# A change to a kernel

A Trainium2 kernel in raw Bass. Each change is traced through the code before it is run; then its result is given, and at the end why.

## The inputs

The reference program's inputs, by name, type and shape:

~~~text
L0_attn_x: float32 [8, 512, 128]
L0_attn_Wq: float32 [128, 128]
L0_attn_Wk: float32 [128, 128]
L0_attn_Wv: float32 [128, 128]
L0_attn_Wo: float32 [128, 128]
L0_attn_bo: float32 [128]
L0_attn_denom_bias: float32 [1, 16, 1, 1]
L0_ffn_Wg: float32 [128, 8]
L0_ffn_W1: float32 [8, 128, 512]
L0_ffn_b1: float32 [8, 512]
L0_ffn_W2: float32 [8, 512, 128]
L0_ffn_b2: float32 [8, 128]
L1_attn_Wq: float32 [128, 128]
L1_attn_Wk: float32 [128, 128]
L1_attn_Wo: float32 [128, 128]
L1_attn_U_b: float32 [128, 32]
L1_attn_V_b: float32 [128, 32]
L1_attn_W_b: float32 [128, 32]
L1_attn_bias_b: float32 [128]
L1_attn_U_t: float32 [128, 32]
L1_attn_V_t: float32 [128, 32]
L1_attn_W_t: float32 [128, 32]
L1_attn_X_t: float32 [128, 32]
L1_attn_bias_t: float32 [128]
L1_attn_alpha: float32 []
L1_ffn_centroids: float32 [8, 128]
L1_ffn_ln_g: float32 [128]
L1_ffn_ln_b: float32 [128]
L1_ffn_w1: float32 [8, 128, 512]
L1_ffn_b1: float32 [8, 512]
L1_ffn_w2: float32 [8, 512, 128]
L1_ffn_b2: float32 [8, 128]
~~~

## The kernel

This version passes the check below. Parts that the changes do not touch are left out, as marked.

~~~python
import concourse.bass as bass
from concourse import mybir
from contextlib import ExitStack
def sequence_stack_kernel(nc, I, out):
    f32 = mybir.dt.float32
    bf16 = mybir.dt.bfloat16
    i32 = mybir.dt.int32
    u32 = mybir.dt.uint32
    ALU = mybir.AluOpType
    ACT = mybir.ActivationFunctionType
    AX = mybir.AxisListType
    Cp = ACT.Copy
    B, S, D = 8, 512, 128
    P = 128
    T = S // P
    H, HD = 16, 8
    E, F = 8, 512
    FC = F // P
    R = 32
    NT = B * T
    CAP = B * S // E
    PARTS = 3
    MROW = 96
    SCALE = float(HD) ** -0.5
    EPS = 1e-5
    QUADS = H // 4
    UNITS = 10
    UB = QUADS * UNITS
    Q_PART = [0, 0, 1, 1, 0, 2]
    K_PART = [0, 1, 0, 1, 2, 0]
    HH = H // 2
    MCOLS = P // HH
    STRIDE = B * S + P
    TILES = 2 * B * S // P + E
    DUMP = E * STRIDE
    WAYS = 16
    DIGITS = [20, 16, 12, 8, 4, 0]
    ROUNDS = 2 * len(DIGITS) - 1
    ROW = 2 * D + 1
    ctx = ExitStack()
    with ctx:
        def sb(name, shape, dt=f32):
            return ctx.enter_context(nc.sbuf_tensor(name, shape, dt))
        def sem(name):
            return ctx.enter_context(nc.semaphore("s_" + name))
        def later(b):
            return not (isinstance(b, int) and b == 0)
        def spread_count(n, buf):
            return 12 * 16 // 2 * (n - buf) + 12 * 16
# ... lines 50 to 53 left out
        before = sb("before", [P, P], bf16)
# ... lines 55 to 88 left out
        POS = sb("POS", [P, NT, 2])
        GATE = sb("GATE", [P, NT, 2])
# ... lines 91 to 102 left out
        def at(n, shape, dt=f32):
# ... lines 104 to 116 left out
        QP = [at("QP", [H, S], bf16) for i in range(2)]
        KP = [at("KP", [H, S], bf16) for i in range(2)]
        PR = at("PR", [2, UNITS, S])
# ... lines 120 to 124 left out
        NM = [sb(f"NM{i}", [P, T, MCOLS, HH], bf16) for i in range(2)]
        NMT = [sb(f"NMT{i}", [PARTS * HH, S], bf16) for i in range(2)]
        mrest = sb("mrest", [P, T, HH])
        M = sb("M", [P, T, H])
        Vaug = [sb(f"Vaug{i}", [P, T, H, 32]) for i in range(2)]
        OT = [sb(f"OT{i}", [P, S]) for i in range(2)]
# ... lines 131 to 147 left out
        XS = [at("XS", [D]) for i in range(2)]
        XST = [at("XST", [P]) for i in range(2)]
        W1C = [at("W1C", [F]) for i in range(2)]
        HT = [at("HT", [F]) for i in range(2)]
        YS = [at("YS", [D]) for i in range(2)]
# ... lines 153 to 168 left out
        XN = at("XN", [NT, ROW])
        y_at = place[0]
        Y = [[at("Y", [T, D]) for j in range(2)] for i in range(2)]
# ... lines 172 to 175 left out
        GB = sb("GB", [P, T, 2])
# ... lines 177 to 215 left out
        XR = [at("XR", [T, ROW]) for i in range(4)]
        XET = at("XET", [S])
        assert place[0] <= 5700
        place[0] = y_at + 7000
        HE = at("HE", [FC, S])
        OE = [at("OE", [T, D]) for i in range(2)]
        bank = [ctx.enter_context(nc.psum_tensor(f"bank{i}", [P, S], f32)) for i in range(8)]
        bA, bB, bC = bank[5], bank[6], bank[7]
        q_dram = nc.dram_tensor("q_dram", (PARTS, P, S), bf16, kind="Internal").ap()
        k_dram = nc.dram_tensor("k_dram", (PARTS, P, S), bf16, kind="Internal").ap()
        m_dram = nc.dram_tensor("m_dram", (2, PARTS * HH, S), bf16, kind="Internal").ap()
        x1_dram = nc.dram_tensor("x1_dram", (B, P, T, D), f32, kind="Internal").ap()
        xs_dram = nc.dram_tensor("xs_dram", (E * STRIDE, D), f32, kind="Internal").ap()
        ys_dram = nc.dram_tensor("ys_dram", (TILES * P, D), f32, kind="Internal").ap()
        sc_dram = nc.dram_tensor("sc_dram", (B, E, S), f32, kind="Internal").ap()
        xe_dram = nc.dram_tensor("xe_dram", (B * S, ROW), f32, kind="Internal").ap()
        names = ("x1save x1load first const rows uready weff weffc init init_act qk r1 q1 q2 q3 v vready sa mx nm nmt nmtc mspill st ex pv ocopy "
                 "ntr nrm attt atc wo x1 x1t x1tc lg gd ge ohr rk posr xT xtok xres var rstd "
                 "xs_t xs_c h w1c hg y ys xload ystore table pads posc pcopy gath x3 x3c n3c mixed x2t x2tc ab g yl n3 n3t n3tc sc scc "
                 "asn tot scst kload dconst keys rep hiread loread turned turnedt rk3 rk3m pos3 wload stageB stageC xeload xet xetc he heg ye yes yestore yg fin store posw cleared w2free scat scatE gpos").split()
        s = {n: sem(n) for n in names}
        rearr = [[sem(f"rearr{hf}_{buf}") for buf in range(2)] for hf in range(2)]
        mrow = [sem("mrow0"), sem("mrow1")]
        scat = [sem(f"scat{buf}") for buf in range(2)]
        x1save = [sem(f"x1save{buf}") for buf in range(2)]
        xload, ystore, x1load, gath, oscat, scst = ([sem(f"{n}{buf}") for buf in range(2)]
                                                            for n in ("xload", "ystore", "x1load", "gath", "oscat", "scst"))
        xeload = [sem(f"xeload{buf}") for buf in range(4)]
        spill = [sem(f"spill{i}") for i in range(PARTS)]
        dch, pch = sem("dve_chain"), sem("pool_chain")
        first_loads = [(wq0, "wq0"), (wk0, "wk0"), (wv0, "wv0"), (identb, "identb"), (mask_a, "mask_a"), (mask_t, "mask_t")]
        loads = [(expdb, "denom_bias"), (identf, "identf"), (before, "before"),
# ... lines 248 to 256 left out
        ROWS = ("bo0", "denom_bias", "lng", "lnb")
        block = ctx.enter_context(nc.Block())
        @block.sync
        def _(sp):
            def load_xT(b, buf):
                sp.dma_start(xT[buf], I["xT"][b, :, :]).then_inc(s["xT"], 16)
            load_xT(0, 0)
            for t, n in first_loads:
                sp.dma_start(t[:], I[n]).then_inc(s["first"], 16)
            sp.wait_ge(s["xT"], 16)
            load_xT(1, 1)
            def load_constants():
                for t, n in loads:
                    sp.dma_start(t[:], I[n].partition_broadcast(P) if n in ROWS else I[n]).then_inc(s["const"], 16)
                for dst, n in small:
                    sp.dma_start(dst, I[n]).then_inc(s["const"], 16)
            def spill_parts(n):
                for part in range(PARTS):
                    sp.wait_ge(s[("q1", "q2", "q3")[part]], 2 * n + 2)
                    sp.dma_start(q_dram[part], qparts[part]).then_inc(spill[part], 16)
                    sp.dma_start(k_dram[part], kparts[part]).then_inc(spill[part], 16)
            def spread(n, hf, buf):
                for part in range(PARTS):
                    if hf == 0:
                        sp.wait_ge(spill[part], 32 * n + 32)
                    for dst, src, order in ((QP[buf], q_dram, Q_PART), (KP[buf], k_dram, K_PART)):
                        for g in range(6):
                            if order[g] == part:
                                sp.dma_start(dst[g * HD:(g + 1) * HD, hf * HH:(hf + 1) * HH, :],
                                             src[part].rearrange("(f h d) n -> f d h n", f=2, d=HD)[hf]).then_inc(rearr[hf][buf], 16)
            def max_rows(n, hf, buf):
                sp.wait_ge(s["nmtc"], 2 * n + hf + 1)
                sp.dma_start(m_dram[hf], NMT[hf][:]).then_inc(s["mspill"], 16)
                sp.wait_ge(s["mspill"], 32 * n + 16 * hf + 16)
                sp.dma_start(QP[buf][MROW:MROW + PARTS, hf * HH:(hf + 1) * HH, :],
                             m_dram[hf].rearrange("(q h) n -> q h n", q=PARTS)).then_inc(mrow[hf], 16)
            def spill_wait_reads(n, buf):
                for hf in range(2):
                    sp.wait_ge(rearr[hf][buf], spread_count(n, buf))
            sp.wait_ge(s["rows"], 1)
            spill_parts(0)
            spread(0, 0, 0)
            spread(0, 1, 0)
            load_constants()
            spill_wait_reads(0, 0)
            spill_parts(1)
            spread(1, 0, 1)
            spread(1, 1, 1)
            max_rows(0, 0, 0)
            def step(b, buf, prev=True, nxt=True):
                if nxt:
                    sp.wait_ge(s["v"], b + 1)
                    load_xT((b + 2) % B, buf)
                max_rows(b, 1, buf)
                if prev:
                    if not (isinstance(b, int) and b == 1):
                        sp.wait_ge(s["x1"], b - 1)
                    sp.dma_start(xres[:], I["x"][b - 1, :, :].rearrange("(t p) d -> p t d", p=P)).then_inc(s["xtok"], 16)
                if nxt:
                    spill_wait_reads(b + 1, 1 - buf)
                    spill_parts(b + 2)
                    sp.wait_ge(s["st"], UB * b + UB // 2)
                    spread(b + 2, 0, buf)
                    max_rows(b + 1, 0, 1 - buf)
                    sp.wait_ge(s["st"], UB * b + UB)
                    spread(b + 2, 1, buf)
            def save_x1(n, buf):
                sp.wait_ge(s["x1"], n + 1)
                sp.dma_start(x1_dram[n, :, :, :], Xb[buf][:]).then_inc(x1save[buf], 16)
            step(0, 0, prev=False)
            with sp.Fori(0, 3) as i:
# ... lines 328 to 342 left out
            sp.wait_ge(s["pads"], 16 * E)
            def load_slots(j, buf, first=False):
                if not first:
                    sp.wait_ge(s["xs_t"], j - 1)
                row = sp.value_load(tableb[0:1, 0, bass.ds(j, 1)], min_val=0, max_val=E * STRIDE - P)
                sp.dma_start(XS[buf], xs_dram[bass.ds(row, P), :]).then_inc(xload[buf], 16)
            def store_slots(j, buf):
                sp.wait_ge(s["ys"], j + 1)
                sp.dma_start(ys_dram[bass.ds(j * P, P), :], YS[buf]).then_inc(ystore[buf], 16)
# ... lines 352 to 372 left out
            def load_x1(b, buf):
                if not isinstance(b, int) or b >= 2:
                    sp.wait_ge(s["mixed"], b - 1)
                sp.dma_start(Xb[buf][:], x1_dram[b, :, :, :]).then_inc(x1load[buf], 16)
            def store_scores(b, buf):
                sp.wait_ge(s["scc"], b + 1)
                sp.dma_start(sc_dram[b, :, :], score[buf][0:E, :]).then_inc(scst[buf], 16)
# ... lines 380 to 399 left out
        def _(pe):
            mm, tr = nc.tensor.matmul, nc.tensor.transpose
            def project_qk(n, buf):
                mm(bB[:], wq0[:], xT[buf], start=True, stop=True).then_inc(s["qk"], 1)
                mm(bC[:], wk0[:], xT[buf], start=True, stop=True).then_inc(s["qk"], 1)
            def project_v(n, buf, bk):
                for t in range(T):
                    last = mm(bk[:, t * P:(t + 1) * P], xT[buf][:, t * P:(t + 1) * P], wv0[:], start=True, stop=True)
                last.then_inc(s["v"], 1)
            def sa_unit(n, buf, q, k):
                u = q * UNITS + k
                if not (isinstance(n, int) and n == 0 and u < 2):
                    pe.wait_ge(s["mx"], 2 * UB * n + 2 * (u - 1))
                bk = bank[u % 2]
                def qk(cols, h, t):
                    w = (t + 1) * P
                    mm(bk[:, cols:cols + w], QP[buf][0:MROW, h, t * P:(t + 1) * P], KP[buf][0:MROW, h, 0:w], start=True, stop=False)
                    return mm(bk[:, cols + w - P:cols + w], identb[:], mask_a[:], start=False, stop=True)
# ... lines 418 to 423 left out
                else:
                    h = 4 * q + 2 * (k - 8)
                    qk(0, h, 1)
                    last = qk(2 * P, h + 1, 1)
                last.then_inc(s["sa"], 1)
            def st_unit(n, buf, q, k):
                u = q * UNITS + k
                if not (isinstance(n, int) and n == 0 and u < 2):
                    pe.wait_ge(s["ex"], UB * n + u - 1)
                bk = bank[2 + u % 2]
                def kq(cols, h, t):
                    w = S - t * P
                    mm(bk[:, cols:cols + w], KP[buf][:, h, t * P:(t + 1) * P], QP[buf][:, h, t * P:S], start=True, stop=False)
                    return mm(bk[:, cols:cols + P], identb[:], mask_t[:], start=False, stop=True)
# ... lines 438 to 443 left out
                else:
                    h = 4 * q + 2 * (k - 8)
                    kq(0, h, 2)
                    last = kq(2 * P, h + 1, 2)
                last.then_inc(s["st"], 1)
            def pv(n, buf, q):
                pe.wait_ge(s["ex"], UB * n + UNITS * (q + 1))
                if not (isinstance(n, int) and n == 0 and q == 0):
                    pe.wait_ge(s["ocopy"], QUADS * n + q)
                pr = PR[:, q % 2]
                for u in (0, 1, 3, 2):
                    w = S - u * P
                    for j in range(4):
                        src = {0: pr[:, j, 0:w], 1: pr[:, 4 + j, 0:w], 3: pr[:, 4 + j, 3 * P:4 * P],
                               2: pr[:, 8 + j // 2, (j % 2) * 2 * P:(j % 2 + 1) * 2 * P]}[u]
                        last = mm(bank[4][32 * j:32 * j + 32, u * P:S], Vaug[buf][:, u, 4 * q + j, :], src,
                                  start=(u == 0), stop=(u == 2))
                last.then_inc(s["pv"], 1)
            def tokens_first(n, q, bk):
                pe.wait_ge(s["ocopy"], QUADS * n + q + 1)
                for t in range(T):
                    last = tr(bk[:, t * P:(t + 1) * P], OT[q % 2][:, t * P:(t + 1) * P], identf[:])
                last.then_inc(s["ntr"], 1)
            def max_transpose(n, hf, bk):
                pe.wait_ge(s["nm"], 2 * n + hf + 1)
                for t in range(T):
                    last = tr(bk[:].bitcast(bf16)[:, t * P:(t + 1) * P], NM[hf][:, t, :, :], identb[:])
                last.then_inc(s["nmt"], 1)
            def att_transpose(n):
                pe.wait_ge(s["nrm"], QUADS * (n + 1))
                for t in range(T):
                    last = tr(bA[:, t * P:(t + 1) * P], att[:, t, :], identf[:])
                last.then_inc(s["attt"], 1)
            def out_project(n):
                pe.wait_ge(s["atc"], n + 1)
                for t in range(T):
                    last = mm(bA[:, t * P:(t + 1) * P], attT[:, t * P:(t + 1) * P], wo0[:], start=True, stop=True)
                last.then_inc(s["wo"], 1)
            def x1_transpose(n, buf):
                pe.wait_ge(s["x1"], n + 1)
                for t in range(T):
                    last = tr(bA[:, t * P:(t + 1) * P], Xb[buf][:, t, :], identf[:])
                last.then_inc(s["x1t"], 1)
            def gate_logits(n):
                pe.wait_ge(s["x1tc"], n + 1)
                for t in range(T):
                    last = mm(bB[:, t * E:(t + 1) * E], X1T[:, t * P:(t + 1) * P], wg[:], start=True, stop=True)
                last.then_inc(s["lg"], 1)
            def ranks(n):
                pe.wait_ge(s["ohr"], n + 1)
                mm(bA[:, 0:T * E], before[:], ohb[:], start=True, stop=True)
                mm(bA[:, T * E:2 * T * E], onesb[:], ohb[:], start=True, stop=True).then_inc(s["rk"], 1)
            pe.wait_ge(s["first"], n_first)
            pe.wait_ge(s["xT"], 16)
            project_qk(0, 0)
            project_v(0, 0, bA)
            pe.wait_ge(s["r1"], 2)
            pe.wait_ge(s["xT"], 32)
            project_qk(1, 1)
            pe.wait_ge(s["init"], 1)
            pe.wait_ge(s["rows"], 2)
            for q in range(QUADS):
                if q % 2 == 0:
                    pe.wait_ge(rearr[q // 2][0], spread_count(0, 0))
                for k in range(UNITS):
                    sa_unit(0, 0, q, k)
                if q == 2:
                    pe.wait_ge(s["r1"], 4)
                    max_transpose(0, 0, bC)
            pe.wait_ge(s["const"], n_const)
            pe.wait_ge(s["uready"], 1)
            mm(bank[2][:, 0:3 * R], wq1[:], vcat[:], start=True, stop=True)
            mm(bank[3][:, 0:2 * R], wk1[:], wcat[:], start=True, stop=True)
            mm(bank[4][0:2 * R + 1, 0:D], ucat[:], wo1[:], start=True, stop=True).then_inc(s["weff"], 1)
            pe.wait_ge(s["weffc"], 1)
            def step(b, buf, prev=True, nxt=True, nxt2=True):
                o = 1 - buf
                for q in range(QUADS):
# ... lines 522 to 525 left out
                    for k in range(UNITS):
# ... lines 527 to 531 left out
                        if q == 0 and k == 4:
                            if prev:
                                pe.wait_ge(s["nrm"], QUADS * b - 1)
                            pe.wait_ge(s["nmtc"], 2 * b + 1)
                            max_transpose(b, 1, bC)
                        if q == 0 and k == 8 and prev:
# ... lines 538 to 540 left out
                        if q == 1 and k == 1 and nxt:
                            if prev and not (isinstance(b, int) and b == 1):
                                pe.wait_ge(s["gd"], b - 1)
                            pe.wait_ge(s["nmtc"], 2 * b + 2)
                            pe.wait_ge(s["xT"], 16 * (b + 3))
                            project_qk(b + 2, buf)
# ... lines 547 to 550 left out
                        if q == 1 and k == 6 and nxt:
                            pe.wait_ge(s["r1"], 2 * b + 6)
                            pe.wait_ge(s["pv"], QUADS * b) if later(b) else None
                            project_v(b + 1, o, bB)
                        if q == 1 and k == 8:
# ... lines 556 to 560 left out
                        if q == 2 and k == 7 and nxt:
                            pe.wait_ge(s["vready"], b + 2)
                            max_transpose(b + 1, 0, bB)
                        if q == 2 and k == 8:
# ... lines 565 to 570 left out
                        if q == 3 and k == 4 and prev:
                            if nxt:
                                pe.wait_ge(s["nmtc"], 2 * b + 3)
                            gate_logits(b - 1)
                        if q == 3 and k == 8:
# ... lines 576 to 593 left out
            pe.wait_ge(s["posr"], B)
            def slot_transpose(j, buf, first=False):
                pe.wait_ge(xload[buf], 8 * (j - buf) + 16)
                if not first:
                    pe.wait_ge(s["xs_c"], j - 1)
                tr(bank[6 + buf][:, 0:P], XS[buf], identf[:]).then_inc(s["xs_t"], 1)
            def up(j, buf, first=False):
                pe.wait_ge(s["xs_c"], j + 1)
                pe.wait_ge(s["w1c"], j + 1)
                if not first:
                    pe.wait_ge(s["hg"], j - 1)
                for f in range(FC):
                    last = mm(bank[buf][:, f * P:(f + 1) * P], W1C[buf][:, f * P:(f + 1) * P], XST[buf], start=True, stop=True)
                last.then_inc(s["h"], 1)
            def down(j, buf, first=False):
                e = pe.value_load(tableb[0:1, 1, bass.ds(j, 1)], min_val=0, max_val=E - 1)
                pe.wait_ge(s["hg"], j + 1)
                if not first:
                    pe.wait_ge(s["ys"], j - 1)
                for f in range(FC):
                    last = mm(bank[2 + buf][:, 0:D], HT[buf][:, f * P:(f + 1) * P], w2[:, bass.ds(e, 1), f, :].rearrange("p o d -> p (o d)"),
                              start=(f == 0), stop=(f == FC - 1))
                last.then_inc(s["y"], 1)
# ... lines 617 to 636 left out
            def x2_products(b, buf):
                pe.wait_ge(s["mixed"], b + 1)
                for t in range(T):
                    last = tr(bank[6 + buf][:, t * P:(t + 1) * P], X2[buf][:, t, :], identf[:])
                last.then_inc(s["x2t"], 1)
                pe.wait_ge(s["x2tc"], b + 1)
                mm(bank[2 * buf][0:3 * R, :], wa[:], X2T[buf], start=True, stop=True)
                mm(bank[2 * buf + 1][0:3 * R, :], wb[:], X2T[buf], start=True, stop=True).then_inc(s["ab"], 1)
            def low_rank_out(b, buf):
                pe.wait_ge(s["g"], b + 1)
                if not isinstance(b, int) or b >= 2:
                    pe.wait_ge(s["scc"], b - 1)
                for t in range(T):
                    last = mm(bank[4 + buf][:, t * P:(t + 1) * P], G[buf][0:2 * R + 1, t * P:(t + 1) * P], uc[:], start=True, stop=True)
                last.then_inc(s["yl"], 1)
            def router_scores(b, buf):
                pe.wait_ge(s["n3"], b + 1)
                for t in range(T):
                    last = tr(bank[6 + buf][:, t * P:(t + 1) * P], N3b[buf][:, t, :], identf[:])
                last.then_inc(s["n3t"], 1)
                pe.wait_ge(s["n3tc"], b + 1)
                mm(bank[4 + buf][0:E, :], cent[:], N3T[buf], start=True, stop=True).then_inc(s["sc"], 1)
            def mixer(b, buf, nxt=True):
                if nxt:
                    x2_products(b + 1, 1 - buf)
                    low_rank_out(b + 1, 1 - buf)
                router_scores(b, buf)
# ... lines 664 to 671 left out
            def to_ways(bk, keys, e):
                mm(bk[:], pick[0:B * E, e, :], keys[0:B * E], start=True, stop=True).then_inc(s["rep"], 1)
# ... lines 674 to 694 left out
            def rows_transpose(e):
                pe.wait_ge(xeload[e % 4], 16 * (e // 4 + 1))
                for t in range(T):
                    last = tr(bank[6][:, t * P:(t + 1) * P], XR[e % 4][:, t, D:2 * D], identf[:])
                last.then_inc(s["xet"], 1)
# ... lines 700 to 720 left out
        def _(act):
            A = nc.scalar.activation
            def q_first(n):
                for i, (dst, bk) in enumerate(((qparts[0], bB), (kparts[0], bC))):
                    act.wait_ge(s["qk"], 2 * n + i + 1)
                    if later(n):
                        act.wait_ge(spill[0], 32 * n)
                    A(dst, bk[:], Cp).then_inc(s["q1"], 1)
            def v_copy(n, buf, bk):
                act.wait_ge(s["v"], n + 1)
                A(Vaug[buf][:, :, :, 0:HD], bk[:].rearrange("p (t h d) -> p t h d", t=T, h=H), Cp).then_inc(s["vready"], 1)
            def nmt_copy(n, hf, bk):
                act.wait_ge(s["nmt"], 2 * n + hf + 1)
                if later(n):
                    act.wait_ge(s["mspill"], 32 * n - 16 + 16 * hf)
                A(NMT[hf][:], bk[:].bitcast(bf16)[0:PARTS * HH, 0:S], Cp).then_inc(s["nmtc"], 1)
            def o_copy(n, q):
                act.wait_ge(s["pv"], QUADS * n + q + 1)
                if not (isinstance(n, int) and n == 0 and q < 2):
                    act.wait_ge(s["ntr"], QUADS * n + q - 1)
                A(OT[q % 2][:], bank[4][:], Cp).then_inc(s["ocopy"], 1)
            q_first(0)
            v_copy(0, 0, bA)
            act.wait_ge(s["r1"], 2)
            q_first(1)
            act.dma_start(w1[:], I["w1a"]).then_inc(s["wload"], 16)
            act.dma_start(w2[:], I["w2a"]).then_inc(s["wload"], 16)
            act.dma_start(b1c[:], I["b1a"]).then_inc(s["wload"], 16)
            nmt_copy(0, 0, bC)
            act.wait_ge(s["const"], n_const)
            A(expdb[:], expdb[:], ACT.Exp).then_inc(s["init_act"], 1)
            def step(b, buf, prev=True, nxt=True):
                o = 1 - buf
                for q in range(QUADS):
                    for k in range(UNITS):
                        u = q * UNITS + k
                        act.wait_ge(s["st"], UB * b + u + 1)
                        if k == 0 and not (isinstance(b, int) and b == 0 and q < 2):
                            act.wait_ge(s["pv"], QUADS * b + q - 1)
                        A(PR[:, q % 2, k, :], bank[2 + u % 2][:], ACT.Exp, scale=SCALE).then_inc(s["ex"], 1)
                        if q == 0 and k == 5:
                            if prev:
                                o_copy(b - 1, 3)
                            nmt_copy(b, 1, bC)
                        if q == 1 and k == 2 and nxt:
                            q_first(b + 2)
                        if k == 4 and q >= 1:
                            o_copy(b, q - 1)
                        if q == 1 and k == 7 and prev:
                            act.wait_ge(s["attt"], b)
                            A(attT[:], bA[:], Cp).then_inc(s["atc"], 1)
                        if q == 1 and k == 8 and nxt:
                            v_copy(b + 1, o, bB)
                        if q == 2 and k == 9 and nxt:
                            nmt_copy(b + 1, 0, bB)
                        if q == 3 and k == 0 and prev:
                            x1t_copy(b - 1)
                        if q == 3 and k == 7 and prev:
                            gate_exp(b - 1)
            def x1t_copy(n):
                act.wait_ge(s["x1t"], n + 1)
                A(X1T[:], bA[:], Cp).then_inc(s["x1tc"], 1)
            def gate_exp(n):
                act.wait_ge(s["gd"], n + 1)
                A(gate[:, :, 1], gate[:, :, 0], ACT.Exp).then_inc(s["ge"], 1)
# ... lines 786 to 795 left out
            act.wait_ge(s["table"], 1)
            def slots(j, buf, first=False):
                act.wait_ge(s["xs_t"], j + 1)
                if not first:
                    act.wait_ge(s["h"], j - 1)
                A(XST[buf], bank[6 + buf][:, 0:P], Cp).then_inc(s["xs_c"], 1)
            def hidden(j, buf, first=False):
                e = act.value_load(tableb[0:1, 1, bass.ds(j, 1)], min_val=0, max_val=E - 1)
                act.wait_ge(s["h"], j + 1)
                if not first:
                    act.wait_ge(s["y"], j - 1)
                for f in range(FC):
                    last = A(HT[buf][:, f * P:(f + 1) * P], bank[buf][:, f * P:(f + 1) * P], ACT.Gelu_apprx_tanh,
                             bias=b1c[:, bass.ds(e, 1), f:f + 1].rearrange("p o f -> p (o f)"))
                last.then_inc(s["hg"], 1)
# ... lines 811 to 824 left out
            def x2_copy(b, buf):
                act.wait_ge(s["x2t"], b + 1)
                A(X2T[buf], bank[6 + buf][:], Cp).then_inc(s["x2tc"], 1)
            def mixer(b, buf, nxt=True):
                if nxt:
                    x2_copy(b + 1, 1 - buf)
                act.wait_ge(s["x3"], b + 1)
                A(XN[:, bass.ds(b * T, T), 0:D], X3b[buf], Cp).then_inc(s["x3c"], 1)
                act.wait_ge(s["n3t"], b + 1)
                A(N3T[buf], bank[6 + buf][:], Cp).then_inc(s["n3tc"], 1)
                A(XN[:, bass.ds(b * T, T), D:2 * D], N3b[buf], Cp).then_inc(s["n3c"], 1)
                act.wait_ge(s["sc"], b + 1)
                if not isinstance(b, int) or b >= 2:
                    act.wait_ge(scst[buf], 8 * (b - buf))
                A(score[buf][0:E, :], bank[4 + buf][0:E, :], Cp).then_inc(s["scc"], 1)
# ... lines 840 to 845 left out
            mixer(6, 0)
            mixer(7, 1, nxt=False)
            for e in range(E):
                act.wait_ge(s["xet"], e + 1)
                if e >= 1:
                    act.wait_ge(s["he"], e * FC)
                A(XET, bank[6][:], Cp).then_inc(s["xetc"], 1)
                if e >= 1:
                    act.wait_ge(s["ye"], e)
                for f in range(FC):
                    act.wait_ge(s["he"], e * FC + f + 1)
                    A(HE[:, f, :], bank[(e * FC + f) % 4][:], ACT.Gelu_apprx_tanh, bias=b1c[:, e, f:f + 1]).then_inc(s["heg"], 1)
        @block.gpsimd
        def _(pool):
            g = nc.gpsimd
            g.memset(half[:], -0.5)
            g.memset(run[:], 0.0)
            for i in range(2):
                g.memset(NM[i][:], 0.0)
            g.memset(onesb[:], 1.0)
            g.memset(zeros[:], 0.0).then_inc(s["init"], 1)
            def after_wait(k):
                g.tensor_tensor(pool_junk[:, k:k + 1], half[:, 0:1], half[:, 0:1], ALU.add)
            def parts(n):
                for i, (dst, src) in enumerate(((qparts[1], qrest), (kparts[1], krest))):
                    pool.wait_ge(s["r1"], 2 * n + i + 1)
                    if later(n):
                        pool.wait_ge(spill[1], 32 * n)
                        after_wait(i)
                    g.tensor_copy(dst, src).then_inc(s["q2"], 1)
                for i, (dst, src, sub) in enumerate(((qparts[2], qrest, qparts[1]), (kparts[2], krest, kparts[1]))):
                    pool.wait_ge(s["q2"], 2 * n + i + 1)
                    if later(n):
                        pool.wait_ge(spill[2], 32 * n)
                    g.tensor_tensor(dst, src, sub, ALU.subtract).then_inc(s["q3"], 1)
            def rsqrt(n, x=rstd):
                pool.wait_ge(s["var"], n)
                g.tensor_tensor(x[:], x[:], half[:], ALU.pow).then_inc(s["rstd"], 1)
            def residual(n):
                pool.wait_ge(s["xtok"], 16 * n + 16)
                g.tensor_tensor(xres[:], xres[:], bo0[:].rearrange("p (o d) -> p o d", o=1).to_broadcast([P, T, D]), ALU.add)\
                 .then_inc(s["xres"], 1)
            def scatter(n, buf):
                pool.wait_ge(s["posr"], n + 1)
                if not isinstance(n, int):
                    after_wait(2)
                for t in range(T):
                    for i in range(2):
                        g.indirect_dma_start(xs_dram, bass.IndirectOffsetOnAxis(ap=posb[buf][:, t, i:i + 1], axis=0),
                                             Xb[buf][:, t, :], None).then_inc(scat[buf], 16)
            parts(0)
            parts(1)
            def step(b, buf, prev=True, nxt=True):
                if prev:
                    residual(b - 1)
                if nxt:
                    parts(b + 2)
                if prev:
                    rsqrt(b)
                    scatter(b - 1, 1 - buf)
            step(0, 0, prev=False)
            with pool.Fori(0, 3) as i:
                step(2 * i + 1, 1)
                step(2 * i + 2, 0)
            step(7, 1, nxt=False)
            residual(7)
            rsqrt(8)
            scatter(7, 1)
            pool.wait_ge(s["table"], 1)
            for e in range(E):
                g.indirect_dma_start(xs_dram, bass.IndirectOffsetOnAxis(ap=padi[:, e:e + 1], axis=0),
# ... lines 917 to 919 left out
            g.memset(onesf, 1.0).then_inc(s["cleared"], 1)
            pool.wait_ge(s["ys"], TILES)
            for buf in range(2):
                pool.wait_ge(ystore[buf], 8 * TILES)
            def gather(b, buf, halves=(0, 1)):
                if 0 in halves:
                    pool.wait_ge(s["gpos"], b + 1)
                    if not isinstance(b, int):
                        after_wait(3)
                for hf in halves:
                    for t in range(2 * hf, 2 * hf + 2):
                        for i in range(2):
                            g.indirect_dma_start(Y[buf][i][:, t, :], None, ys_dram,
                                                 bass.IndirectOffsetOnAxis(ap=posb[buf][:, t, i:i + 1], axis=0)).then_inc(gath[buf], 16)
            def mixer(b, buf, ahead=True, nxt=True):
                o = 1 - buf
                if nxt:
                    rsqrt(8 + 3 * b + 2, rstdc[o])
                k = 3 if nxt else 2
                rsqrt(8 + 3 * b + k, rstdc[buf])
                if ahead:
                    gather(b + 3, o, (0,))
                rsqrt(8 + 3 * b + k + 1, rstdc[buf])
                if ahead:
                    gather(b + 3, o, (1,))
# ... lines 945 to 954 left out
            mixer(7, 1, ahead=False, nxt=False)
            pool.wait_ge(s["pos3"], 1)
            pool.wait_ge(s["x3c"], B)
            pool.wait_ge(s["n3c"], B)
            for t in range(NT):
                g.indirect_dma_start(xe_dram, bass.IndirectOffsetOnAxis(ap=pos3i[:, t:t + 1], axis=0),
                                     XN[:, t, :], None).then_inc(s["scatE"], 16)
            out_rows = out.rearrange("b n d -> (b n) d")
            for e in range(E):
                rsqrt(8 + 24 + e + 1)
                pool.wait_ge(s["fin"], e + 1)
                for t in range(T):
                    g.indirect_dma_start(out_rows, bass.IndirectOffsetOnAxis(ap=XR[e % 4][:, t, 2 * D:ROW].bitcast(i32), axis=0),
                                         OE[e % 2][:, t, :], None).then_inc(oscat[e % 2], 16)
        @block.vector
        def _(dve):
            v = nc.vector
            state = {"n": 0, "off": 0}
            def link(ins):
                ins.then_inc(dch, 1)
                state["n"] += 1
                dve.wait_ge(dch, state["off"] + state["n"])
            def layer_norm(dst, src, count, signal=None):
                for t in range(T):
                    last = v.bn_stats(stats[:, t, :], src[:, t, :])
                link(last)
                v.tensor_copy(junk[:, 0:1], half[:, 0:1])
                for t in range(T):
                    last = v.bn_aggr(mv[:, t, :], stats[:, t, :])
                link(last)
                v.tensor_scalar(rstd[:], mv[:, :, 1], EPS, None, ALU.add).then_inc(s["var"], 1)
                dve.wait_ge(s["rstd"], count)
                for t in range(T):
                    last = v.tensor_scalar(dst[:, t, :], src[:, t, :], mv[:, t, 0:1], rstd[:, t:t + 1], ALU.subtract, ALU.mult)
                return last
            for i in range(2):
                v.memset(QP[i], 0.0)
                v.memset(KP[i][0:MROW], 0.0)
                last = v.memset(KP[i][MROW:P], 1.0)
            last.then_inc(s["rows"], 1)
            for i in range(2):
                v.memset(Vaug[i][:, :, :, HD + 1:32], 0.0)
                last = v.memset(Vaug[i][:, :, :, HD:HD + 1], 1.0)
            last.then_inc(s["rows"], 1)
            def q_rest(n):
                for i, (rest, p0, bk) in enumerate(((qrest, qparts[0], bB), (krest, kparts[0], bC))):
                    dve.wait_ge(s["q1"], 2 * n + i + 1)
                    if later(n):
                        dve.wait_ge(s["q3"], 2 * n)
                    v.tensor_tensor(rest, bk[:], p0, ALU.subtract).then_inc(s["r1"], 1)
            def maxima(n, q, k):
                u = q * UNITS + k
                dve.wait_ge(s["sa"], UB * n + u + 1)
                bk = bank[u % 2]
                h = 4 * q + k % 4
                if k < 4:
                    last = v.tensor_reduce(M[:, 3, h:h + 1], bk[:], AX.X, ALU.max)
                elif k < 8:
                    v.tensor_reduce(M[:, 2, h:h + 1], bk[:, 0:3 * P], AX.X, ALU.max)
                    last = v.tensor_reduce(M[:, 0, h:h + 1], bk[:, 3 * P:4 * P], AX.X, ALU.max)
                else:
                    h = 4 * q + 2 * (k - 8)
                    last = v.tensor_reduce(M[:, 1, h:h + 2], bk[:].rearrange("p (h n) -> p h n", h=2), AX.X, ALU.max)
                last.then_inc(s["mx"], 2)
            def negate_maxima(n, hf):
                m = M[:, :, hf * HH:(hf + 1) * HH]
                nm = NM[hf]
                dve.wait_ge(s["mx"], 2 * UB * n + UB * (hf + 1))
                link(v.tensor_scalar(nm[:, :, 0, :], m, -1.0, None, ALU.mult))
                link(v.scalar_tensor_tensor(mrest[:], m, -1.0, nm[:, :, 0, :], ALU.mult, ALU.subtract))
                link(v.tensor_copy(nm[:, :, 1, :], mrest[:]))
                v.tensor_tensor(nm[:, :, 2, :], mrest[:], nm[:, :, 1, :], ALU.subtract).then_inc(s["nm"], 1)
            def normalize(n, q, bk):
                dve.wait_ge(s["ntr"], QUADS * n + q + 1)
                o = bk[:].rearrange("p (t h c) -> p t h c", t=T, h=4)
                dq = expdb[:, 4 * q:4 * q + 4].rearrange("p (o h) -> p o h", o=1).to_broadcast([P, T, 4])
                link(v.tensor_tensor(den[:], o[:, :, :, HD], dq, ALU.add))
                link(v.reciprocal(den[:], den[:]))
                v.tensor_tensor(att[:, :, q * 32:(q + 1) * 32].rearrange("p t (h d) -> p t h d", h=4), o[:, :, :, 0:HD],
                                den[:].rearrange("p t (h o) -> p t h o", o=1).to_broadcast([P, T, 4, HD]), ALU.mult)\
                 .then_inc(s["nrm"], 1)
            def attention_norm(n, buf):
                dve.wait_ge(s["wo"], n + 1)
                dve.wait_ge(s["xres"], n + 1)
                link(v.tensor_tensor(res[:], bA[:].rearrange("p (t d) -> p t d", t=T), xres[:], ALU.add))
                if not isinstance(n, int) or n >= 2:
                    dve.wait_ge(scat[buf], 16 * T * (n - buf))
                    dve.wait_ge(x1save[buf], 8 * (n - buf))
                layer_norm(Xb[buf], res, n + 1).then_inc(s["x1"], 1)
            def choose(n, buf):
# ... lines 1045 to 1065 left out
            def positions(n, buf):
                dve.wait_ge(s["rk"], n + 1)
                link(v.tensor_copy(tpre[:, 0, :], run[:]))
                for t in range(T):
                    link(v.tensor_tensor(tpre[:, t + 1, :], tpre[:, t, :], bA[:, (T + t) * E:(T + t + 1) * E], ALU.add))
                link(v.tensor_copy(run[:], tpre[:, T, :]))
                link(v.tensor_tensor(posf[:], bA[:, 0:T * E].rearrange("p (t e) -> p t e", t=T), tpre[:, 0:T, :], ALU.add))
                link(v.tensor_tensor(posf[:], posf[:], ebase[:].rearrange("p (o e) -> p o e", o=1).to_broadcast([P, T, E]), ALU.add))
                for i in range(2):
                    last = v.tensor_tensor(oh[:, i], oh[:, i], posf[:], ALU.mult)
                link(last)
                link(v.tensor_reduce(pos2[:], oh[:], AX.X, ALU.add))
                link(v.tensor_copy(POS[:, bass.ds(n * T, T), :], pos2[:].rearrange("p i t -> p t i")))
                v.tensor_copy(posb[buf][:], pos2[:].rearrange("p i t -> p t i")).then_inc(s["posr"], 1)
            q_rest(0)
            q_rest(1)
            dve.wait_ge(s["init"], 1)
            for q in range(QUADS):
                for k in range(UNITS):
                    maxima(0, q, k)
                if q % 2:
                    negate_maxima(0, q // 2)
            dve.wait_ge(s["const"], n_const)
            dve.wait_ge(s["init_act"], 1)
            v.tensor_scalar(ucat[:, R:2 * R], ucat[:, R:2 * R], alpha[:], None, ALU.mult)
            v.scalar_tensor_tensor(ucat[:, 2 * R:2 * R + 1], bias_t[:], alpha[:], ucat[:, 2 * R:2 * R + 1], ALU.mult,
                                   ALU.add).then_inc(s["uready"], 1)
            dve.wait_ge(s["weff"], 1)
            v.tensor_copy(wa[:], bank[2][:, 0:3 * R])
            v.tensor_copy(wb[:, 0:2 * R], bank[3][:, 0:2 * R])
            v.tensor_copy(uc[:], bank[4][0:2 * R + 1, 0:D]).then_inc(s["weffc"], 1)
            def step(b, buf, prev=True, nxt=True):
                o = 1 - buf
                for q in range(QUADS):
                    for k in range(UNITS):
                        if nxt:
                            maxima(b + 1, q, k)
                        if q == 0 and k == 9 and prev:
                            normalize(b - 1, 3, bA)
                        if q == 1 and k == 3 and nxt:
                            q_rest(b + 2)
                        if k == 9 and q >= 1:
                            normalize(b, q - 1, bC)
                        if q == 2 and k == 1 and prev:
                            attention_norm(b - 1, o)
                        if q == 3 and k == 5 and prev:
                            choose(b - 1, o)
                    if nxt and q % 2:
                        negate_maxima(b + 1, q // 2)
                if prev:
                    positions(b - 1, o)
            PER = [0]
            def counted(b, buf, **k):
                state["n"] = 0
                step(b, buf, **k)
                return state["n"]
# ... lines 1122 to 1125 left out
            LPS = 37
# ... lines 1127 to 1165 left out
            def expert_of(j):
                return dve.value_load(tableb[0:1, 1, bass.ds(j, 1)], min_val=0, max_val=E - 1)
            def weights(j, buf, first=False):
                if not first:
                    dve.wait_ge(s["h"], j - 1)
                v.tensor_copy(W1C[buf], w1[:, bass.ds(expert_of(j), 1), :].rearrange("p o f -> p (o f)")).then_inc(s["w1c"], 1)
            def bias_down(j, buf, first=False):
                dve.wait_ge(s["y"], j + 1)
                if not first:
                    dve.wait_ge(ystore[buf], 8 * (j - buf))
                v.tensor_tensor(YS[buf], bank[2 + buf][:, 0:D], b2a[:, bass.ds(expert_of(j), 1), :].rearrange("p o f -> p (o f)"),
                                ALU.add).then_inc(s["ys"], 1)
# ... lines 1178 to 1190 left out
            def send_positions(b, buf):
                v.tensor_copy(posb[buf][:], ypos[:, bass.ds(b * T, T), :]).then_inc(s["gpos"], 1)
            def norm_stats(src, buf):
                for t in range(T):
                    last = v.bn_stats(statsc[buf][:, t, :], src[:, t, :])
                link(last)
                v.tensor_copy(junk[:, 0:1], half[:, 0:1])
                for t in range(T):
                    last = v.bn_aggr(mvc[buf][:, t, :], statsc[buf][:, t, :])
                link(last)
                v.tensor_scalar(rstdc[buf][:], mvc[buf][:, :, 1], EPS, None, ALU.add).then_inc(s["var"], 1)
            def norm_apply(dst, src, buf, count):
                dve.wait_ge(s["rstd"], count)
                for t in range(T):
                    last = v.tensor_scalar(dst[:, t, :], src[:, t, :], mvc[buf][:, t, 0:1], rstdc[buf][:, t:t + 1], ALU.subtract, ALU.mult)
                return last
# ... lines 1207 to 1220 left out
            def x2_norm(b, buf, count):
                norm_apply(X2[buf], resc[buf], buf, count).then_inc(s["mixed"], 1)
            def low_rank(b, buf):
                dve.wait_ge(s["ab"], b + 1)
                pa, pb = bank[2 * buf], bank[2 * buf + 1]
                link(v.tensor_tensor_scan(SC[buf][0:3 * R, :], onesf[0:3 * R, :], pb[0:3 * R, :], 0.0, ALU.mult, ALU.add))
                link(v.tensor_tensor(SCN[buf][0:3 * R, :], SC[buf][0:3 * R, :], inv_count[0:3 * R, :], ALU.mult))
                v.tensor_tensor(G[buf][0:R, :], pa[0:R, :], SCN[buf][0:R, :], ALU.mult)
                link(v.tensor_tensor(TZ[buf][R:2 * R, :], pa[2 * R:3 * R, :], SCN[buf][2 * R:3 * R, :], ALU.mult))
                v.tensor_tensor(G[buf][R:2 * R, :], TZ[buf][R:2 * R, :], SCN[buf][R:2 * R, :], ALU.mult).then_inc(s["g"], 1)
            def add_low_rank(b, buf):
                dve.wait_ge(s["yl"], b + 1)
                dve.wait_ge(s["mixed"], b + 1)
                link(v.tensor_tensor(resc[buf], bank[4 + buf][:].rearrange("p (t d) -> p t d", t=T), X2[buf], ALU.add))
                norm_stats(resc[buf], buf)
            def x3_norm(b, buf, count):
                if not isinstance(b, int) or b >= 2:
                    dve.wait_ge(s["x3c"], b - 1)
                norm_apply(X3b[buf], resc[buf], buf, count).then_inc(s["x3"], 1)
                dve.wait_ge(s["x3"], b + 1)
                norm_stats(X3b[buf], buf)
            def n3_norm(b, buf, count):
                link(norm_apply(resc[buf], X3b[buf], buf, count))
                link(v.tensor_tensor(resc[buf], resc[buf], lng[:].rearrange("p (o d) -> p o d", o=1).to_broadcast([P, T, D]), ALU.mult))
                if not isinstance(b, int) or b >= 2:
                    dve.wait_ge(s["n3c"], b - 1)
                v.tensor_tensor(N3b[buf], resc[buf], lnb[:].rearrange("p (o d) -> p o d", o=1).to_broadcast([P, T, D]), ALU.add).then_inc(s["n3"], 1)
            def mixer(b, buf, ahead=True, nxt=True):
                o = 1 - buf
                k = 8 + 3 * b + (3 if nxt else 2)
                if nxt:
                    combine(b + 1, o, ahead)
                add_low_rank(b, buf)
                if nxt:
                    x2_norm(b + 1, o, k - 1)
                x3_norm(b, buf, k)
                if nxt:
                    low_rank(b + 1, o)
                n3_norm(b, buf, k + 1)
# ... lines 1260 to 1266 left out
            LPM = 15
# ... lines 1268 to 1280 left out
            K = slice(0, B * E)
# ... lines 1282 to 1310 left out
            def nothing(n):
                pass
            all_digits = list(range(len(DIGITS)))
            OFFSET = float(B * S // 2)
# ... lines 1315 to 1319 left out
                def settle_last(n):
                    if e and n == 0:
                        link(v.scalar_tensor_tensor(free, lo, th[:, 1:2], kept, ALU.is_lt, ALU.mult))
                    if e and n == 1:
                        link(v.tensor_copy(turned, free) if e == 1 else v.tensor_tensor(turned, turned, free, ALU.add))
# ... lines 1325 to 1331 left out
                def keep(n):
                    if n == 0:
                        if e == 0:
                            link(v.tensor_scalar(kept, hi, th[:, 0:1], None, ALU.is_le))
                        else:
                            link(v.scalar_tensor_tensor(kept, hi, th[:, 0:1], free, ALU.is_le, ALU.mult))
                    if n == 1 and e < E - 2:
                        dve.wait_ge(s["rep"], 3 + 2 * e)
                        link(v.tensor_tensor(kepthi, kept, bank[2][:], ALU.mult))
                        v.tensor_copy(junk[:, 3:4], half[:, 0:1]).then_inc(s["hiread"], 1)
# ... lines 1342 to 1372 left out
def kernel(**inputs):
# ... lines 1374 to 1418 left out
    arrays, I = {}, {}
    for n, x in arr.items():
        x = np.ascontiguousarray(x)
        arrays["in_" + n] = x
        I[n] = nc.dram_tensor("in_" + n, x.shape, mb.dt.from_np(x.dtype), kind="ExternalInput").ap()
    out = nc.dram_tensor("out_x", (8, 512, 128), mb.dt.float32, kind="ExternalOutput").ap()
# ... lines 1425 to 1428 left out
~~~

## The check

Each version is built for the chip and then run in the instruction-level simulator with its race detector on. The run must end, and the outputs must be finite and agree with the reference within bounds. A version can fail by a data race, a semaphore race, a deadlock, NaN or inf, wrong values, a read of memory that it has not written, or a refusal by the build. The simulator fills memory that was never written with NaN and refuses most reads of bytes that still belong to an earlier tile. The race detector takes semaphore waits and drains, with what follows from them, as order. Queue order serves between TensorE's matmuls and transposes, except in the row-tile case below; on another engine it does not order a compute instruction's write after an earlier compute instruction's read, whatever the distance. It also counts as data races, when nothing orders them, two engines on one PSUM bank and 32-partition quadrant, reads included; two matmuls from different row tiles of one tiling mode into one bank and quadrant; and two Pool instructions in which different Q7 cores both read or both write the same 16 partitions, the cores being counted from each operand's start partition. A wait on an engine's compute instruction covers its earlier compute instructions. Most reads of SBUF or PSUM bytes last written under another tensor's name are refused, padding included.

## Change 1, to the kernel above

~~~diff
--- before.py
+++ after.py
@@ -229,7 +229,7 @@
         ys_dram = nc.dram_tensor("ys_dram", (TILES * P, D), f32, kind="Internal").ap()
         sc_dram = nc.dram_tensor("sc_dram", (B, E, S), f32, kind="Internal").ap()
         xe_dram = nc.dram_tensor("xe_dram", (B * S, ROW), f32, kind="Internal").ap()
-        names = ("x1save x1load first const rows uready weff weffc init init_act qk r1 q1 q2 q3 v vready sa mx nm nmt nmtc mspill st ex pv ocopy "
+        names = ("x1save x1load first const rows rowsk uready weff weffc init init_act qk r1 q1 q2 q3 v vready sa mx nm nmt nmtc mspill st ex pv ocopy "
                  "ntr nrm attt atc wo x1 x1t x1tc lg gd ge ohr rk posr xT xtok xres var rstd "
                  "xs_t xs_c h w1c hg y ys xload ystore table pads posc pcopy gath x3 x3c n3c mixed x2t x2tc ab g yl n3 n3t n3tc sc scc "
                  "asn tot scst kload dconst keys rep hiread loread turned turnedt rk3 rk3m pos3 wload stageB stageC xeload xet xetc he heg ye yes yestore yg fin store posw cleared w2free scat scatE gpos").split()
@@ -294,12 +294,15 @@
                 for hf in range(2):
                     sp.wait_ge(rearr[hf][buf], spread_count(n, buf))
             sp.wait_ge(s["rows"], 1)
+            sp.wait_ge(s["rowsk"], 1)
             spill_parts(0)
             spread(0, 0, 0)
             spread(0, 1, 0)
             load_constants()
             spill_wait_reads(0, 0)
             spill_parts(1)
+            sp.wait_ge(s["rows"], 2)
+            sp.wait_ge(s["rowsk"], 3)
             spread(1, 0, 1)
             spread(1, 1, 1)
             max_rows(0, 0, 0)
@@ -501,7 +504,7 @@
             pe.wait_ge(s["xT"], 32)
             project_qk(1, 1)
             pe.wait_ge(s["init"], 1)
-            pe.wait_ge(s["rows"], 2)
+            pe.wait_ge(s["rows"], 3)
             for q in range(QUADS):
                 if q % 2 == 0:
                     pe.wait_ge(rearr[q // 2][0], spread_count(0, 0))
@@ -858,6 +861,9 @@
         @block.gpsimd
         def _(pool):
             g = nc.gpsimd
+            two_ones = 1.0 + 0x3F80 / 2.0 ** 23
+            g.memset(KP[0][MROW:P].bitcast(f32), two_ones).then_inc(s["rowsk"], 1)
+            pool.wait_ge(s["rowsk"], 1)
             g.memset(half[:], -0.5)
             g.memset(run[:], 0.0)
             for i in range(2):
@@ -894,6 +900,10 @@
                         g.indirect_dma_start(xs_dram, bass.IndirectOffsetOnAxis(ap=posb[buf][:, t, i:i + 1], axis=0),
                                              Xb[buf][:, t, :], None).then_inc(scat[buf], 16)
             parts(0)
+            g.memset(KP[1][0:MROW].bitcast(f32), 0.0).then_inc(s["rowsk"], 1)
+            pool.wait_ge(s["rowsk"], 2)
+            g.memset(KP[1][MROW:P].bitcast(f32), two_ones).then_inc(s["rowsk"], 1)
+            pool.wait_ge(s["rowsk"], 3)
             parts(1)
             def step(b, buf, prev=True, nxt=True):
                 if prev:
@@ -987,15 +997,8 @@
                 for t in range(T):
                     last = v.tensor_scalar(dst[:, t, :], src[:, t, :], mv[:, t, 0:1], rstd[:, t:t + 1], ALU.subtract, ALU.mult)
                 return last
-            for i in range(2):
-                v.memset(QP[i], 0.0)
-                v.memset(KP[i][0:MROW], 0.0)
-                last = v.memset(KP[i][MROW:P], 1.0)
-            last.then_inc(s["rows"], 1)
-            for i in range(2):
-                v.memset(Vaug[i][:, :, :, HD + 1:32], 0.0)
-                last = v.memset(Vaug[i][:, :, :, HD:HD + 1], 1.0)
-            last.then_inc(s["rows"], 1)
+            v.memset(QP[0].bitcast(f32), 0.0)
+            v.memset(KP[0][0:MROW].bitcast(f32), 0.0).then_inc(s["rows"], 1)
             def q_rest(n):
                 for i, (rest, p0, bk) in enumerate(((qrest, qparts[0], bB), (krest, kparts[0], bC))):
                     dve.wait_ge(s["q1"], 2 * n + i + 1)
@@ -1078,7 +1081,12 @@
                 link(v.tensor_copy(POS[:, bass.ds(n * T, T), :], pos2[:].rearrange("p i t -> p t i")))
                 v.tensor_copy(posb[buf][:], pos2[:].rearrange("p i t -> p t i")).then_inc(s["posr"], 1)
             q_rest(0)
+            v.memset(QP[1].bitcast(f32), 0.0).then_inc(s["rows"], 1)
             q_rest(1)
+            for i in range(2):
+                v.memset(Vaug[i][:, :, :, HD + 1:32], 0.0)
+                last = v.memset(Vaug[i][:, :, :, HD:HD + 1], 1.0)
+            last.then_inc(s["rows"], 1)
             dve.wait_ge(s["init"], 1)
             for q in range(QUADS):
                 for k in range(UNITS):
~~~

### Trace

1. Hunks in order.
   - `names` gains `rowsk`: one more semaphore.
   - Sync adds `wait_ge(s["rowsk"], 1)` before `spill_parts(0)`. It also adds `rows >= 2` and `rowsk >= 3` before `spread(1, 0, 1)`.
   - Tensor's wait on `rows` goes from 2 to 3.
   - Pool begins with a memset of `KP[0][96:128]` viewed as f32, with value `two_ones`, increment and wait. After `parts(0)` it fills `KP[1][0:96]` with 0 and `KP[1][96:128]` with `two_ones`, with waits at 2 and 3.
   - Vector's opening block becomes memsets of `QP[0]` and `KP[0][0:96]` as f32 (rows = 1).
   - Vector memsets `QP[1]` between `q_rest(0)` and `q_rest(1)` (rows = 2). The `Vaug` memsets move after `q_rest(1)` (rows = 3).

2. Semaphore budget. The old `names` string holds 108 words. The printed lists add rearr 4, mrow 2, scat 2, x1save 2, six pairs 12, xeload 4, spill 3 and the two chains, which makes 139. With `rowsk` it is 140, below the 256 on the core, of which some are reserved.

3. The constant. 1.0 in fp32 is 0x3F800000. Adding 0x3F80 / 2^23 sets the low mantissa bits to 0x3F80, so the word is 0x3F803F80, which is two bf16 values of 1.0. The value needs 14 mantissa bits and is exact in fp32. A row of `KP` is 16 * 512 bf16, so the last dimension of 512 becomes 256 words with nothing left over. Zero words are two bf16 zeros. The values match the old fills.

4. Legality of the views. `at` is left out, so its offset arithmetic cannot be read. `[H, S]` in bf16 is 16 KiB per partition and dense, and the arena default is f32, which suggests word-aligned places. SBUF operands at partition 0 (96 rows) and 96 (32 rows) were already used by the old memsets. Pool writes only SBUF here. The builder's handling of a bf16 view cast to f32 is not printed. The code does use `.bitcast` elsewhere on slices, such as `bk[:].bitcast(bf16)`.

5. Coverage, buffer by buffer. Old code: QP 0 and 1 full, KP 0 and 1 rows 0:96 zero and 96:128 one, both `Vaug`. New code: QP[0] and KP[0][0:96] on Vector, KP[0][96:128] on Pool, QP[1] on Vector, KP[1][0:96] and KP[1][96:128] on Pool, `Vaug` for both i. Every byte still has a writer.

6. Pool neighbours. With the cores counted from the start partition, a memset at partitions 96..127 runs on cores 0 and 1, while `g.memset(half[:], -0.5)` writes 96..127 with cores 6 and 7. Is this pair ordered? `pool.wait_ge(s["rowsk"], 1)` stands between them, and the Trainium skill's GPSIMD reference names such a wait on the producer's completion semaphore as the remedy where a Pool instruction reads partitions that a different core wrote. Ordered.

7. Second Pool group. `parts(0)` writes with its operands on all 128 partitions. Next comes `KP[1][0:MROW]` from partition 0 on cores 0 to 5, the same cores as before for those partitions. Then `wait_ge(s["rowsk"], 2)`, which also covers the earlier `parts(0)` instructions on partitions 96..127. Then comes the memset at 96, then `wait_ge(s["rowsk"], 3)` before `parts(1)` and its `after_wait(0)`. No pair of different cores on one 16-partition block is left open.

8. Sync and buffer 0. `spread(0, ...)` writes `QP[0]` and `KP[0]` partitions 0..47. Sync has waited for `rows >= 1`, whose increment is on the KP[0] memset and covers the QP[0] memset before it. `max_rows(0, 0, 0)` writes QP[0] 96..98, also after that wait. Write after write is ordered.

9. Sync and buffer 1. `spread(1, 0, 1)` writes QP[1] and KP[1]. `rows >= 2` is the increment on QP[1]. `rowsk >= 3` covers both KP[1] fills. Nothing issued before these waits touches buffer 1: `spill_parts(1)` reads `qparts` and `kparts` only. Ordered.

10. Tensor's reads of buffer 0. `sa_unit(0, 0, ...)` reads QP[0] and KP[0] rows 0:96. `rows >= 3` covers all Vector fills, and `rearr[...][0]` covers the DMAs. `kq` reads `KP[buf][:, h, ...]`, including 96..127 from Pool. Tensor never waits on `rowsk`; is that a race? `pe.wait_ge(s["init"], 1)` waits for the later Pool memset of `zeros`, so it covers the KP[0] one.

11. Tensor's reads of buffer 1. They begin inside `step(0, 0)`, whose wait lines 522 to 525 are left out. By the pattern of `rearr[q // 2][0]` they wait on `rearr[hf][1]`. Those DMAs were issued after Sync passed `rowsk >= 3`, so the Pool fills precede the reads through Sync. A further printed line gives the same order: `max_transpose(0, 1, bC)` and what follows come late, but the `r1 >= 4` wait alone would not cover Pool. The order therefore rests on the spread DMAs, which any correct read of their data must wait for.

12. `Vaug`. ACT's `v_copy(0, 0, bA)` writes columns 0:8 and now runs before the memsets of columns 8 and 9:32. Do they overlap? `Vaug[buf][:, :, :, 0:HD]` against `HD:HD + 1` and `HD + 1:32` are disjoint for HD = 8, and ACT did not wait for `rows` before either. The reader is `pv`, on Tensor after `rows >= 3`. Both i are filled before that third increment.

13. Deadlock trace. Vector reaches rows = 1 at once and Pool reaches rowsk = 1 and init. Tensor does `project_qk(0, 0)`, giving qk = 2. ACT gives q1 = 2, then `q_rest(0)` gives r1 = 2. Pool `parts(0)` gives q2 = 2, q3 = 2, then the KP[1] fills bring rowsk to 3. Vector's QP[1] gives rows = 2. Sync's spills bring spill[i] to 32. Tensor after `r1 >= 2` and xT does `project_qk(1, 1)` before its wait for rows 3. ACT `q_first(1)` needs qk 3 and 4 and spill[0] 32, so q1 = 4. `q_rest(1)` needs q3 >= 2, so r1 = 4, then rows = 3. Pool `parts(1)` needs r1 and spill[1] 32, both available. Sync's `spill_parts(1)` gets q1, q2, q3 at 4, then finds rows at 2 or more and rowsk 3. The chain has no cycle.

14. Could the higher rows count starve the first `sa_unit`? It happens after the third increment, and `maxima(0, ...)` is issued by Vector after that increment, so Vector does not wait on Tensor before giving it.

15. Semaphore races. `rows` is raised by Vector only and `rowsk` by Pool only. The three Pool increments are each followed by a wait for the new value. Vector's three stand in queue order with `q_rest` waits between. No wait can be met by a different increment.

16. PSUM and chains. The moved fills touch SBUF only. `q_rest` still reads bB and bC after q1, and Tensor rewrites them after `r1 >= 2`. No `link` was added, so the `dch` count is unchanged. QP[1] and `Vaug` have no earlier readers, so no write follows an unguarded read.

17. Weighing. The riskiest new access is Tensor's read of KP[1][96:128], now written by Pool. It closes through `sp.wait_ge(s["rowsk"], 3)` and the `rearr` increments behind it. The Q7 core overlap at partition 96 closes by the three waits on `rowsk`. What remains open is the builder's acceptance of the widening bitcast and the unseen waits in `step`. The forecast is that the version passes.

Verdict before the run: it passes the check (chance of passing: 86 in 100).

### Result

The version passed the check.

## Why change 1 passed

A near version failed with a data race:

~~~text
RaceCondition: Serialization hazard (Pool instruction with Q7 core 0 writing SBUF partitions 96-111 then Pool instruction with Q7 core 6 writing SBUF partitions 96-111): the earlier instruction is Pool instruction #5 and engine Pool is only synchronized with Pool instructions through #4 when the current instruction issues; two Q7 cores both reading, or both writing, the same 16 SBUF partitions at the same time can corrupt data and hang the Pool engine (seen on trn2 hardware). Make the Pool engine wait for the earlier instruction's completion before it issues the current one.
Earlier instruction:
[cut]
~~~

From that version to this one:

~~~diff
--- before.py
+++ after.py
@@ -303,5 +303,5 @@
             spill_parts(1)
             sp.wait_ge(s["rows"], 2)
-            sp.wait_ge(s["rowsk"], 2)
+            sp.wait_ge(s["rowsk"], 3)
             spread(1, 0, 1)
             spread(1, 1, 1)
@@ -864,4 +864,5 @@
             two_ones = 1.0 + 0x3F80 / 2.0 ** 23
             g.memset(KP[0][MROW:P].bitcast(f32), two_ones).then_inc(s["rowsk"], 1)
+            pool.wait_ge(s["rowsk"], 1)
             g.memset(half[:], -0.5)
             g.memset(run[:], 0.0)
@@ -900,6 +901,8 @@
                                              Xb[buf][:, t, :], None).then_inc(scat[buf], 16)
             parts(0)
-            g.memset(KP[1][0:MROW].bitcast(f32), 0.0)
+            g.memset(KP[1][0:MROW].bitcast(f32), 0.0).then_inc(s["rowsk"], 1)
+            pool.wait_ge(s["rowsk"], 2)
             g.memset(KP[1][MROW:P].bitcast(f32), two_ones).then_inc(s["rowsk"], 1)
+            pool.wait_ge(s["rowsk"], 3)
             parts(1)
             def step(b, buf, prev=True, nxt=True):
~~~

The easiest place to break was Pool. `g.memset(KP[0][MROW:P].bitcast(f32), two_ones)` starts at partition 96, so cores 0 and 1 write 96-127. `g.memset(half[:], -0.5)`, from partition 0, reaches the same rows through cores 6 and 7. The message states the deciding rule: Pool must wait for the earlier instruction's completion before it issues the other. The Trainium skill's GPSIMD reference adds that program order does not hold the Q7 cores together.

`pool.wait_ge(s["rowsk"], 1)` gives that wait here. The near version lacked it and was refused for core 0, then core 6, on 96-111. The printed part of the message names no tensors; its low id #5 makes the `KP[0]` memset and `half` the likely pair.

The same shape recurs around `KP[1][MROW:P]`. `wait_ge(s["rowsk"], 2)` separates it from the full-height writes of `parts(0)`, and `wait_ge(s["rowsk"], 3)` from `parts(1)`. The near version had neither wait; whether they alone would be missed was not run.

The extra increment makes the last `KP[1]` fill number 3, so Sync waits for 3 before `spread(1, 0, 1)`. Tensor reads Pool's `KP[0]` rows after `init`, a later Pool increment that covers them.

On a chip. No chip run of this version is shown, and a pass in the simulator leaves that open.

The trace in hindsight. The forecast was right. Steps 6 and 7 decided it: they counted the cores from partition 96 and closed each neighbouring pair with a `rowsk` wait.

Step 3 is false in "needs 14 mantissa bits": the lowest set bit of 0x3F80 is bit 7, so 16 fraction bits are needed; the word is still exact. Step 11 is false in "A further printed line gives the same order": `max_transpose` waits for `nm`, raised by Vector, and that wait does not cover the `KP[1]` fills. Step 14's "Vector does not wait on Tensor before giving it" holds only for direct waits: `q_rest(1)` stands before the third `rows` increment and waits for `q1`, which ACT raises after Tensor's `qk`. No deadlock follows, because Tensor issues `project_qk(1, 1)` before it waits for `rows`.

Step 4 guessed at word alignment behind the left-out body of `at`, and step 11 inferred the `rearr` wait from left-out lines of `step`. The pass settles that the builder takes the widened views and that the detector found the buffer 1 reads ordered.

To carry over. When a fill moved to Pool starts at a partition other than 0, count its Q7 cores from that start and check for a completion wait or an explicit drain on both sides, against Pool instructions that write the same 16 partitions with other cores.
